# A change to a kernel

A Trainium2 kernel in raw Bass. Each change is traced through the code before it is run; then its result is given, and at the end why.

## The inputs

From the reference program:

~~~python
kernel_name = 'mk_perceiver_d4_seqx_r8_3ca508'
~~~

The reference program's inputs, by name, type and shape:

~~~text
x: float32 [1, 128, 512]
ctx_4096: float32 [1, 2048, 512]
mask_BxSxS2_ff0: float32 [1, 128, 2048]
mask_SxS2_bk0: bool [128, 2048]
mask_1x1xSxS2_ff0: float32 [1, 1, 128, 2048]
L0_xattn_wq: float32 [512, 4096]
L0_xattn_wk: float32 [512, 1024]
L0_xattn_wv: float32 [512, 1024]
L0_xattn_wo: float32 [4096, 512]
L0_attn_Wq: float32 [512, 512]
L0_attn_bq: float32 [512]
L0_attn_Wk: float32 [512, 512]
L0_attn_bk: float32 [512]
L0_attn_Wv: float32 [512, 512]
L0_attn_bv: float32 [512]
L0_attn_Wo: float32 [512, 512]
L0_attn_bo: float32 [512]
L0_ffn_weight: float32 [512, 512]
L0_ffn_bias: float32 [512]
L0_ffn_lora_A: float32 [3, 16, 512]
L0_ffn_lora_B: float32 [3, 512, 16]
L0_ffn_lora_start_indices: int32 [4]
L1_xattn_Wq_w: float32 [512, 512]
L1_xattn_Wq_b: float32 [512]
L1_xattn_Wk_w: float32 [512, 512]
L1_xattn_Wk_b: float32 [512]
L1_xattn_fn_w: float32 [512]
L1_xattn_qn_w: float32 [512]
L1_xattn_kn_w: float32 [512]
L1_attn_q_a_w: float32 [512, 192]
L1_attn_q_a_norm_w: float32 [192]
L1_attn_q_b_w: float32 [192, 6144]
L1_attn_kv_a_w: float32 [512, 128]
L1_attn_kv_a_norm_w: float32 [64]
L1_attn_kv_b_w: float32 [64, 8192]
L1_attn_o_w: float32 [4096, 512]
L1_attn_idx_wq_w: float32 [512, 2048]
L1_attn_idx_wk_w: float32 [512, 128]
L1_attn_idx_weights_w: float32 [512, 16]
L1_ffn_gate_w: float32 [8, 512]
L1_ffn_base_w: float32 [512, 512]
L1_ffn_base_b: float32 [512]
L1_ffn_lora_A: float32 [8, 16, 512]
L1_ffn_lora_B: float32 [8, 512, 16]
L2_xattn_w_q: float32 [512, 512]
L2_xattn_w_k: float32 [128, 512]
L2_xattn_w_v: float32 [128, 512]
L2_xattn_w_out: float32 [512, 512]
L2_attn_w_qa: float32 [512, 192]
L2_attn_g_qa: float32 [192]
L2_attn_w_qb: float32 [192, 6144]
L2_attn_w_kva: float32 [512, 128]
L2_attn_g_kva: float32 [64]
L2_attn_w_kvb: float32 [64, 8192]
L2_attn_w_o: float32 [4096, 512]
L2_ffn_W_org: float32 [512, 512]
L2_ffn_lora_down: float32 [8, 512, 64]
L2_ffn_lora_up: float32 [8, 64, 512]
L2_ffn_lora_keys: float32 [8, 128]
L2_ffn_Wq: float32 [128, 512]
L3_xattn_q_proj_w: float32 [4096, 512]
L3_xattn_k_proj_w: float32 [1024, 512]
L3_xattn_v_proj_w: float32 [1024, 512]
L3_xattn_o_proj_w: float32 [512, 4096]
L3_xattn_q_norm_w: float32 [128]
L3_xattn_k_norm_w: float32 [128]
L3_attn_Wqkv: float32 [512, 384]
L3_attn_bqkv: float32 [384]
L3_attn_Wo: float32 [128, 512]
L3_attn_bo: float32 [512]
L3_ffn_codebooks: float32 [32, 32, 16]
L3_ffn_bias: float32 [512]
L3_ffn_ln_weight: float32 [32]
L3_ffn_codes: int32 [32, 512]
L3_ffn_centroids: int32 [32, 32]
~~~

## The kernel

This version passes the check below. Parts that the changes do not touch are left out, as marked.

~~~python
from contextlib import ExitStack
import numpy as np
import concourse.bass as bass
from concourse import mybir
from concourse.alu_op_type import AluOpType as ALU
ACT = mybir.ActivationFunctionType
AX = mybir.AxisListType
F32 = mybir.dt.float32
F32R = mybir.dt.float32r
I32 = mybir.dt.int32
U8 = mybir.dt.uint8
P = 128
D = 512
CT = D // P
SK = 2048
# ... lines 16 to 20 left out
HG = NH // NG
LOWEST = float(np.finfo(np.float32).min)
class Steps:
    def __init__(self, eng, sem, base=0):
        self.eng, self.sem, self.base, self.n = eng, sem, base, 0
# ... lines 26 to 29 left out
class Memory:
# ... lines 31 to 35 left out
    def take(self, name, shape, dt=F32):
        size = int(np.prod(shape[1:])) * mybir.dt.size(dt)
        size = -(-size // self.ALIGN) * self.ALIGN
        at = self.lent_from
        for lo, hi in sorted(self.taken.values()):
            if at + size <= lo:
                break
            at = max(at, hi)
        assert at + size <= self.end, f"{name} does not fit"
        self.taken[name] = (at, at + size)
        return self.nc.alloc_sbuf_tensor_at(name, shape, dt, offset=at)
# ... lines 47 to 62 left out
        self.keys = None
# ... lines 64 to 66 left out
        sb = self.memory.take
        self.x = sb("x", [P, D])
        self.xn_t = sb("xn_t", [P, CT, P])
        self.ctx_t = None
        self.ident = sb("ident", [P, P])
        self.ones = sb("ones", [P, P])
# ... lines 73 to 76 left out
        self.bank = [ctx.enter_context(nc.psum_tensor(f"bank{i}", [P, 512], F32)) for i in range(8)]
# ... lines 78 to 84 left out
        self.ctx_t = self.memory.take("ctx_t", [P, CT, SK])
# ... lines 86 to 88 left out
        self.ctx_t = None
# ... lines 90 to 94 left out
        self.core, self.name = core, name
# ... lines 96 to 99 left out
    def sb(self, name, shape, dt=F32):
        self.names.append(f"{self.name}_{name}")
        return self.core.memory.take(self.names[-1], shape, dt)
    def sem(self, name):
        s = self.ctx.enter_context(self.core.nc.semaphore(f"{self.name}_{name}"))
        self.sems.append(s)
        return s
# ... lines 107 to 114 left out
class LayerNorm:
    def __init__(self, core, st, bank):
        self.core, self.bank = core, bank
# ... lines 118 to 124 left out
        self.rstd_ready = st.sem("ln_rstd_ready")
# ... lines 126 to 138 stand in the diff
        act.wait_ge(self.var_ready, 1)
# ... lines 140 to 143 left out
    def keep_clock(self, pe):
        for _ in range(8):
            pe.matmul(self.bank[:, 0:P], self.core.ident[:], self.core.ident[:], start=True, stop=True)
# ... lines 147 to 152 left out
def rotary_cross_attention(core, name, wkq, wv, wo, mask, ctx_t, rotary):
# ... lines 154 to 160 left out
    with Stage(core, name) as st:
# ... lines 162 to 168 left out
        w_o = st.sb("w_o", [P, HG, D])
        mask_sb = st.sb("mask", [P, SK])
# ... lines 171 to 180 left out
        def issue(sp):
            sp.dma_start(by_chunk, wv[0]).then_inc(w_v_in, 16)
            sp.dma_start(s_sb[:, :, chunk(0)], ctx_t[:, :, chunk(0)]).then_inc(ctx_in[0], 16)
# ... lines 184 to 186 left out
        norm = LayerNorm(core, st, core.bank[0])
# ... lines 188 to 199 left out
        diag_hi = st.sb("diag_hi", [P, HG * P], F32R)
        diag_lo = st.sb("diag_lo", [P, HG * P], F32R)
# ... lines 202 to 212 left out
        neg_max = st.sb("neg_max", [P, HG])
# ... lines 214 to 242 left out
        s_ready = st.sem("s_ready")
        s_seen = st.sem("s_seen")
        s_read = st.sem("s_read")
        max_ready = st.sem("max_ready")
# ... lines 247 to 253 left out
        diag_ready = st.sem("diag_ready")
# ... lines 255 to 259 left out
        q_bank, wo_bank, rinv_bank, out_bank = core.bank[0], core.bank[1], core.bank[2], core.bank[7]
        ring_bank = lambda n: core.bank[3 + n % 4]
        bits = lambda t: t.bitcast(F32)
        def place(i):
            half, kt = divmod(i, KT)
            return values[half * HG:(half + 1) * HG, :, kt, :].rearrange("g p d -> p g d")
        with nc.Block() as block:
            @block.gpsimd
            def _(pool):
                core.clear_stale(pool)
                def group(g):
                    for n in range(4):
                        at = slice(4 * n, 4 * n + 4)
                        pool.wait_ge(v_hi_kept, g * 4 + n + 1)
                        pool.tensor_tensor(v_lo[:, at, :], v_raw[:, at, :], bits(v_hi[:, at, :]),
                                           ALU.subtract).then_inc(v_ready, 1)
# ... lines 276 to 332 left out
            def _(pe):
# ... lines 334 to 337 left out
                def project_values(i):
                    half, kt = divmod(i, KT)
                    keys = slice(kt * P, (kt + 1) * P)
# ... lines 341 to 440 left out
            def _(act):
# ... lines 442 to 484 left out
                def group(g, first=False, last=False):
# ... lines 486 to 502 left out
                    for n in range(4):
                        at = slice(4 * n, 4 * n + 4)
# ... lines 505 to 621 left out
class ContextValues:
# ... lines 623 to 626 left out
        self.core, self.a = core, a
        self.dram = core.nc.dram_tensor("L3x_values", (NG, P, KT, HD), F32, kind="Internal").ap()
        self.st = st = Stage(core, "L3v")
# ... lines 630 to 635 left out
    def place(self, i):
        half, kt = divmod(i, KT)
# ... lines 638 to 641 left out
    def tensor(self, pe, i, bank, part=0, parts=1):
# ... lines 643 to 663 left out
def normed_cross_attention(core, name, wkq, wv, wo, mask, ctx_t, norm_cols):
# ... lines 665 to 670 left out
    with Stage(core, name) as st:
# ... lines 672 to 675 left out
        w_o = st.sb("w_o", [P, HG, D])
        mask_sb = st.sb("mask", [P, SK])
# ... lines 678 to 701 left out
        norm = LayerNorm(core, st, core.bank[0])
# ... lines 703 to 722 left out
        neg_max = st.sb("neg_max", [P, HG])
# ... lines 724 to 759 left out
        s_ready = st.sem("s_ready")
        s_seen = st.sem("s_seen")
        s_read = st.sem("s_read")
        max_ready = st.sem("max_ready")
# ... lines 764 to 770 left out
        diag_ready = st.sem("diag_ready")
# ... lines 772 to 777 left out
        q_bank, wo_bank, rinv_bank, out_bank = core.bank[0], core.bank[1], core.bank[2], core.bank[7]
        ring_bank = lambda n: core.bank[3 + n % 4]
        bits = lambda t: t.bitcast(F32)
# ... lines 781 to 1183 left out
        self.core, self.a = core, a
        self.load_context = core.hold_context()
        self.st = st = Stage(core, "L1k")
# ... lines 1187 to 1191 left out
        self.row = work.sb("row", [P, D])
# ... lines 1193 to 1200 left out
        sem = work.sem
        self.loaded = sem("loaded")
# ... lines 1203 to 1219 left out
        self.st.ctx = self.work.ctx
# ... lines 1221 to 1291 left out
    def vector(self, dve, kt):
        if kt % 4 == 0 and kt < KT:
            j = kt // 4
            dve.wait_ge(self.rstd_f_ready, j + 1)
        if kt < KT:
            dve.wait_ge(self.proj, kt + 1)
            if kt >= 4:
                dve.wait_ge(self.turned, kt - 3)
            dve.scalar_tensor_tensor(self.raw[:, kt % 4, :], self.core.bank[5 + kt % 2][:],
                                     self.rstd_f[:, kt:kt + 1], self.row[:], ALU.mult,
                                     ALU.add).then_inc(self.biased, 1)
# ... lines 1303 to 1322 left out
def per_token_head_attention(core, name, w_qkvo, rows, a):
    nc = core.nc
    H, E = 32, 16
# ... lines 1326 to 1342 left out
        norm = LayerNorm(core, st, core.bank[0])
        core.keys = keys = ContextKeys(core, a)
        core.values = values = ContextValues(core, a)
# ... lines 1346 to 1508 left out
def adapter_ffn(core, name, w_in_dram, rows, up_dram, adapters, rank, gate=False, starts=None,
                clamp_iota=None):
# ... lines 1511 to 1529 left out
        norm = LayerNorm(core, st, core.bank[0])
# ... lines 1531 to 1634 left out
def mixed_adapter_ffn(core, name, w_dram, keys_dram, up_dram):
    nc = core.nc
    A = 8
    with Stage(core, name) as st:
        w = st.sb("w", [P, CT, 2 * D + P])
        keys = st.sb("keys", [P, A])
# ... lines 1641 to 1647 left out
        norm = LayerNorm(core, st, core.bank[0])
# ... lines 1649 to 1728 left out
        self.core, self.a = core, a
        self.st = st = Stage(core, "L3w")
# ... lines 1731 to 1734 left out
        self.loaded = st.sem("loaded")
# ... lines 1736 to 1764 left out
def single_head_attention(core, name, wqkv, wo, qk_cols, rows, a):
    nc = core.nc
    SCALE = float(HD ** -0.5)
    with Stage(core, name) as st:
        w = st.sb("w", [P, CT, 3 * HD])
        w_o = st.sb("w_o", [P, D])
# ... lines 1771 to 1780 left out
        core.codebook = codebook = CodebookWeights(core, a)
        following = yield issue
        norm = LayerNorm(core, st, core.bank[0])
# ... lines 1784 to 1795 left out
        s_ready = st.sem("s_ready")
# ... lines 1797 to 1870 left out
def codebook_ffn(core, name, rows):
# ... lines 1872 to 1874 left out
    with Stage(core, name) as st:
        bias = st.sb("bias", [P, D + N])
        loaded = st.sem("loaded")
# ... lines 1878 to 1880 left out
        norm = LayerNorm(core, st, core.bank[0])
# ... lines 1882 to 1960 left out
def feature_cross_attention(core, name, a):
    nc = core.nc
    with Stage(core, name) as st:
        w = st.sb("w", [P, CT, D])
        ctx_sb = st.sb("ctx", [P, KT, D])
        row_sb = st.sb("rows", [P, 5, D])
# ... lines 1967 to 1969 left out
        def issue(sp):
            sp.dma_start(w[:], a["L1x_w"][:, :, 0:D]).then_inc(w_in, 16)
            sp.dma_start(row_sb[:].rearrange("p r f -> p (r f)"), a["L1x_rows"].to_broadcast([P, 5 * D])).then_inc(rows_in, 16)
# ... lines 1973 to 1978 left out
        keys, k_t, rstd_f = core.keys, core.keys.k_t, core.keys.rstd_f
        norm = LayerNorm(core, st, core.bank[0])
# ... lines 1981 to 1987 left out
        neg_max = st.sb("neg_max", [P, 1])
# ... lines 1989 to 2001 left out
        s_ready = st.sem("s_ready")
        max_ready = st.sem("max_ready")
# ... lines 2004 to 2010 left out
        with nc.Block() as block:
# ... lines 2012 to 2020 left out
            def _(pe):
# ... lines 2022 to 2034 left out
                for j in range(NC):
# ... lines 2036 to 2040 left out
                    mm.then_inc(s_ready, 1)
# ... lines 2042 to 2058 left out
            def _(act):
# ... lines 2060 to 2068 left out
                act.wait_ge(max_ready, 1)
# ... lines 2070 to 2073 left out
                for j in range(0, NC, 2):
                    act.wait_ge(p_turned, j + 1)
                    for kt in range(4 * j, 4 * j + 4):
                        act.activation(p_t[:, kt, :], core.bank[j][:, (kt % 4) * P:(kt % 4 + 1) * P],
                                       ACT.Copy, scale=rstd_f[:, kt:kt + 1]).then_inc(p_t_act, 1)
            @block.vector
            def _(dve):
# ... lines 2081 to 2092 left out
                for j in range(NC):
                    dve.wait_ge(s_ready, j + 1)
                    steps.then(dve.tensor_reduce(part_max[:, j:j + 1], core.bank[4 + j][:], AX.X, ALU.max))
                dve.tensor_reduce(neg_max[:], part_max[:], AX.X, ALU.max, negate=True).then_inc(max_ready, 1)
# ... lines 2097 to 2105 left out
                steps.then(dve.scalar_tensor_tensor(o_sb[:], core.bank[4][:], r_sum[:, 1:2], row_sb[:, 4, :],
                                                    ALU.mult, ALU.mult))
# ... lines 2108 to 2114 stand in the diff
    LAG = 5
    MASKED = -float(2.0 ** 100)
    POOL_TILES = (0, 1, 2, 4, 5, 6, 8, 9, 10, 14)
    with Stage(core, name) as st:
# ... lines 2119 to 2137 stand in the diff
        q_lo = st.sb("q_lo", [P, HG * P], F32R)
# ... lines 2139 to 2150 stand in the diff
        ctx = core.ctx_t
# ... lines 2152 to 2156 left out
        q_sc = [st.sb(f"q_sc{b}", [P, HG * P], F32R) for b in range(2)]
        st.drop("w")
        k_st.append(st.sb("k_st2", [P, SK], F32R))
        context_in = st.sem("context_in")
        stacks_blank = st.sem("stacks_blank")
        mask_ready = st.sem("mask_ready")
        k_proj = st.sem("k_proj")
        q_proj = st.sem("q_proj")
        v_proj = st.sem("v_proj")
# ... lines 2166 to 2173 stand in the diff
        s_read = st.sem("s_read")
# ... lines 2175 to 2181 stand in the diff
        hi_ready = st.sem("hi_ready")
# ... lines 2183 to 2185 left out
        o_kept = st.sem("o_kept")
        o_in = [st.sem(f"o_in{b}") for b in range(2)]
# ... lines 2188 to 2192 left out
        st_bank = lambda t: core.bank[t % 4]
        s_bank = lambda n: core.bank[4 + n % 2]
        out_bank = lambda g: core.bank[6 + g % 2]
        chunks_at = lambda j: [n for n in range(16) if n * 11 // 16 == j]
        bits = lambda t: t.bitcast(F32)
# ... lines 2198 to 2218 stand in the diff
                        pool.tensor_tensor(p_lo[:, t % 8, :], e_of(t), bits(p_hi[:, t % 8, :]),
                                           ALU.subtract).then_inc(low_pool, 1)
            @block.sync
# ... lines 2222 to 2235 stand in the diff
                        sp.dma_start(o_parts[g * E:(g + 1) * E, i, :],
                                     o_st[g % 2][i * E:(i + 1) * E, :]).then_inc(o_in[g % 2], 16)
# ... lines 2238 to 2263 stand in the diff
            @block.tensor
            def _(pe):
# ... lines 2266 to 2280 left out
                def project_v(n, j):
# ... lines 2282 to 2287 left out
                    if j == 3:
# ... lines 2289 to 2294 stand in the diff
                    if g > 0 or n >= 2:
# ... lines 2296 to 2305 stand in the diff
                        if by_pool(t - 4):
                            pe.wait_ge(exp_done, t - 3)
# ... lines 2308 to 2318 stand in the diff
                        pe.wait_ge(low_pool, pool_count(t + 1))
                    else:
                        pe.wait_ge(low_dve, dve_count(t + 1))
                    if j == 0:
                        pe.wait_ge(v_kept, g + 1)
                        if g >= 2:
                            pe.wait_ge(o_kept, g - 1)
                    for p in (p_hi, p_lo):
                        mm = pe.matmul(out_bank(g)[:], v_st[g % 2][:, j * VW:j * VW + P], p[:, t % 8, :],
                                       start=(j == 0 and p is p_hi), stop=(j == KT - 1 and p is p_lo))
                    mm.then_inc(pv_done, 1)
                for n in range(2):
# ... lines 2331 to 2343 stand in the diff
                        turned_score(g, j)
                    if g + 1 < NG:
# ... lines 2346 to 2352 stand in the diff
                    pe.wait_ge(o_scaled, h + 1)
                    mm = pe.matmul(core.bank[1][:], o_parts[:, 0, h * P:(h + 1) * P], w_o[:, h, :], start=(h == 0),
                                   stop=(h == HG - 1))
                mm.then_inc(out_ready, 1)
# ... lines 2357 to 2362 stand in the diff
                act.wait_ge(q_proj, 1)
                act.activation(q_hi[:], core.bank[5][:], ACT.Copy, scale=float(E ** -0.5)).then_inc(hi_kept, 1)
                for n in range(4):
                    act.wait_ge(v_proj, n + 1)
                    act.activation(v_hi[:, 4 * n:4 * n + 4, :], v_bank(n)[:].rearrange("p (k d) -> p k d", k=4),
                                   ACT.Copy).then_inc(hi_kept, 1)
# ... lines 2369 to 2380 stand in the diff
                        act.wait_ge(low_pool, pool_count(t) - 3)
                    act.activation(e_of(t), st_bank(t)[:], ACT.Exp).then_inc(exp_done, 1)
                def round_p(t):
# ... lines 2384 to 2386 left out
                    act.activation(p_hi[:, t % 8, :], e_of(t), ACT.Copy).then_inc(hi_ready, 1)
                keep_max(0)
                for t in range(NG * KT):
                    g, j = t // KT, t % KT
                    if j == 14 and g + 1 < NG:
                        keep_max(g + 1)
# ... lines 2393 to 2397 left out
                round_p(NG * KT - 1)
# ... lines 2399 to 2407 stand in the diff
                    dve.tensor_tensor(k_lo[:, at], k_bank(n)[:], bits(k_hi[:, at]), ALU.subtract).then_inc(lo_kept, 1)
# ... lines 2409 to 2416 stand in the diff
                    dve.tensor_tensor(v_lo[:, at, :], v_bank(n)[:].rearrange("p (k d) -> p k d", k=4),
                                      bits(v_hi[:, at, :]), ALU.subtract).then_inc(lo_kept, 1)
                def take_max(g, n):
                    h, c = n // NC, n % NC
                    dve.wait_ge(s_ready, g * 16 + n + 1)
# ... lines 2422 to 2425 left out
                    dve.tensor_tensor_reduce(junk[:, n % 2, :], s_bank(n)[:], bits(mask_sb[:, c * 512:(c + 1) * 512]), 1.0,
                                             LOWEST, ALU.add, ALU.max, part_max[:, h, c:c + 1]).then_inc(s_read, 1)
# ... lines 2428 to 2441 stand in the diff
                    to = v_st[g % 2][:, 0:KT * VW].rearrange("p (k d) -> p k d", d=VW)
                    for half, v in enumerate((v_hi, v_lo)):
                        copy = dve.tensor_copy(to[:, :, half * E:(half + 1) * E], bits(v[:, :, g * E:(g + 1) * E]))
                    copy.then_inc(v_kept, 1)
                def low_half(t):
                    if 0 <= t < NG * KT and not by_pool(t):
                        dve.wait_ge(hi_ready, t + 1)
                        dve.tensor_tensor(p_lo[:, t % 8, :], e_of(t), bits(p_hi[:, t % 8, :]),
                                          ALU.subtract).then_inc(low_dve, 1)
                split_v(0)
                split_v(1)
                for n in range(16):
                    take_max(0, n)
                    if n == 10:
# ... lines 2456 to 2462 stand in the diff
                for t in range(NG * KT + 2):
                    g, j = t // KT, t % KT
                    if g + 1 < NG:
                        for n in chunks_at(j):
# ... lines 2467 to 2475 stand in the diff
                for b in range(2):
                    dve.wait_ge(o_in[b], 48 * (NG // 2))
                steps.then(dve.tensor_tensor(o_parts[:, 0, :], o_parts[:, 0, :], o_parts[:, 1, :], ALU.add))
                for h in range(HG):
                    at = slice(h * P, (h + 1) * P)
                    steps.then(dve.reciprocal(o_parts[:, 2, at], o_parts[:, 2, at]))
                    dve.tensor_tensor(o_parts[:, 0, at], o_parts[:, 0, at], o_parts[:, 2, at],
# ... lines 2483 to 2485 left out
def latent_attention(core, name, a, causal, eps_inside):
    nc = core.nc
    QR, KR, RD = 192, 64, 64
# ... lines 2489 to 2492 left out
    with Stage(core, name) as st:
        w_a = st.sb("w_a", [P, CT, QR + KR + RD])
        row_sb = st.sb("rows", [P, QR + KR])
        rot = st.sb("rot", [P, 2, RD])
        masked = st.sb("mask", [P, P])
# ... lines 2498 to 2504 stand in the diff
        o_in = [st.sem(f"o_in{b}") for b in range(2)]
        def issue(sp):
            sp.dma_start(w_a[:], a["w_a"]).then_inc(w_a_in, 16)
            sp.dma_start(row_sb[:], a["rows"].to_broadcast([P, QR + KR])).then_inc(rows_in, 16)
            sp.dma_start(rot[:], a["rot"]).then_inc(rows_in, 16)
            sp.dma_start(masked[:], a["causal"]).then_inc(rows_in, 16)
            for b in range(2):
# ... lines 2512 to 2519 stand in the diff
        rstd = st.sb("rstd", [P, 2])
# ... lines 2521 to 2532 left out
        neg_max = st.sb("neg_max", [P, HG])
# ... lines 2534 to 2561 left out
        s_ready = st.sem("s_ready")
        s_masked = st.sem("s_masked")
        max_ready = st.sem("max_ready")
# ... lines 2565 to 2578 left out
        bits = lambda t: t.bitcast(F32)
# ... lines 2580 to 2582 left out
        with nc.Block() as block:
            @block.gpsimd
            def _(pool):
# ... lines 2586 to 2589 left out
                def split_low(g, b):
                    for h in range(HG):
                        pool.wait_ge(wo_hi_ready, g * 4 + h + 1)
                        pool.tensor_tensor(wo_lo[b][:, h, :], w_o[b][:, h, :], bits(wo_hi[b][:, h, :]),
                                           ALU.subtract).then_inc(wo_lo_ready, 1)
                split_low(0, 0)
                split_low(1, 1)
                with pool.Fori(1, NG // 2) as i:
                    for b in range(2):
# ... lines 2599 to 2604 stand in the diff
                def load_projections(n, b):
                    sp.wait_ge(absorbed, n - 1)
# ... lines 2607 to 2610 left out
                def load_output(n, b):
                    sp.wait_ge(wo_lo_ready, n * 4 - 4)
                    sp.dma_start(w_o[b][:], a["o"][n]).then_inc(o_in[b], 16)
# ... lines 2614 to 2622 left out
            def _(pe):
# ... lines 2624 to 2639 left out
                pe.transpose(banks[1][:, 3 * P:4 * P], kc[:, 1, :], core.ident[:]).then_inc(lat_turned, 1)
# ... lines 2641 to 2675 left out
                def score(g):
# ... lines 2677 to 2682 left out
                    mm.then_inc(s_ready, 1)
# ... lines 2684 to 2735 left out
            def _(act):
# ... lines 2737 to 2770 left out
                def step(g, b, i, before=True, this=True, after=True, further=True):
# ... lines 2772 to 2776 left out
                    if this:
                        act.wait_ge(max_ready, g + 1)
# ... lines 2779 to 2783 left out
                    if before:
# ... lines 2785 to 2787 left out
                        act.activation(o_hi[:], per_head(banks[7]), ACT.Copy).then_inc(o_hi_ready, 1)
# ... lines 2789 to 2805 left out
            def _(dve):
# ... lines 2807 to 2817 left out
                half = RD // 2
# ... lines 2819 to 2833 left out
                def keep_rotary(g, used=True):
# ... lines 2835 to 2842 left out
                    for odd in range(2):
                        to = slice(1 - odd, HG, 2)
# ... lines 2845 to 2850 left out
                def keep_turned(g, used=True):
                    dve.wait_ge(pe_turned, g + 1)
                    if used:
                        dve.wait_ge(s_ready, g)
                    for odd in range(2):
                        rows = slice((1 - odd) * RD, (2 - odd) * RD)
# ... lines 2857 to 2859 left out
                def keep_absorbed(g):
                    dve.wait_ge(absorbed, g + 1)
                    for odd in range(2):
                        rows = slice(odd * RD, (odd + 1) * RD)
                        copy = dve.tensor_copy(qk_t[rows, odd:HG:2, :], per_head(banks[1])[rows, odd:HG:2, :])
                    copy.then_inc(qk_copied, 1)
                def step(g, b, before=True, this=True, after=True):
                    if this:
                        dve.wait_ge(s_ready, g + 1)
# ... lines 2869 to 2875 left out
                        dve.tensor_reduce(neg_max[:], s_sb[b][:], AX.X, ALU.max, negate=True).then_inc(max_ready, 1)
                    if after:
                        keep_rotary(g + 1)
                    if before:
                        dve.wait_ge(o_hi_ready, g)
                        dve.tensor_tensor(o_lo[:], per_head(banks[7]), bits(o_hi[:]), ALU.subtract).then_inc(o_lo_ready, 1)
# ... lines 2882 to 2904 left out
STAGE_OF = {
    "L0x": lambda core, name, a: rotary_cross_attention(
        core, name, a["L0x_kq"], a["L0x_v"], a["L0x_o"], a["L0x_mask"], a["ctx_t"],
# ... lines 2908 to 2912 left out
                                             gate=True, clamp_iota=a["iota8"]),
# ... lines 2914 to 2920 stand in the diff
                                                       a["L3a_rows"], a),
    "L3f": lambda core, name, a: codebook_ffn(core, name, a["L3f_rows"]),
    "L3x": lambda core, name, a: normed_cross_attention(
        core, name, a["L3x_kq"], a["L3x_v"], a["L3x_o"], a["L3x_mask"], a["ctx_t"], a["L3x_cols"]),
}
STAGES = ("L0x", "L0a", "L0f", "L1x", "L1a", "L1f", "L2x", "L2a", "L2f", "L3x", "L3a", "L3f")
def load_start(core, a, following):
    nc = core.nc
    with Stage(core, "start") as st:
        loaded = st.sem("loaded")
        with nc.Block() as block:
            @block.sync
            def _(sp):
                sp.dma_start(core.x[:], a["x"]).then_inc(loaded, 16)
                sp.dma_start(core.ident[:], a["ident"]).then_inc(loaded, 16)
                following(sp)
                sp.wait_ge(loaded, 32)
# ... lines 2938 to 2965 left out
        core = Core(nc, ctx)
# ... lines 2967 to 2984 left out
        per_group.append(by_feature(np.concatenate(cols, axis=1)))
# ... lines 2986 to 2988 left out
    return np.arange(positions, dtype=np.float32)[:, None] * inv[None, :]
def layouts(i):
# ... lines 2991 to 3009 left out
    row = lambda *parts: np.concatenate(parts)[None, :]
# ... lines 3011 to 3045 left out
    a["latent_rot"] = np.stack([np.concatenate([cos, cos], 1), np.concatenate([-sin, sin], 1)], axis=1)
    a["causal"] = np.triu(np.full((P, P), LOWEST, f), 1)
    halves = np.r_[0:64:2, 1:64:2]
# ... lines 3049 to 3051 left out
    a.update(latent_layouts("L2a", i["L2_attn_w_qa"], i["L2_attn_w_kva"], i["L2_attn_g_qa"],
                            i["L2_attn_g_kva"], i["L2_attn_w_qb"], i["L2_attn_w_kvb"], i["L2_attn_w_o"],
                            np.arange(64)))
    q_by_place = i["L2_xattn_w_q"].reshape(NG, HG, 16, D).transpose(1, 0, 2, 3).reshape(D, D)
# ... lines 3056 to 3062 stand in the diff
    q_b = q_b.reshape(192, NG, HG, 192).transpose(1, 0, 2, 3)
    q_b = np.concatenate([q_b[..., :128].reshape(NG, 192, 512), q_b[..., 128:][..., order].reshape(NG, 192, 256)], 2)
# ... lines 3065 to 3067 left out
    return {f"{name}_w": by_feature(np.concatenate([q_a, kv_a], axis=1)),
            f"{name}_rows": np.concatenate([g_q, g_kv])[None, :],
            f"{name}_hi": q_b[:, :128], f"{name}_lo": np.concatenate([q_b[:, 128:], vb], axis=2),
            f"{name}_kb": np.concatenate([kb, kb], axis=3),
# ... lines 3072 to 3083 left out
~~~

## The check

Each version is built for the chip and then run in the instruction-level simulator with its race detector on. The run must end, and the outputs must be finite and agree with the reference within bounds. A version can fail by a data race, a semaphore race, a deadlock, NaN or inf, wrong values, a read of memory that it has not written, or a refusal by the build. The simulator fills memory that was never written with NaN and refuses most reads of bytes that still belong to an earlier tile. The race detector takes semaphore waits and drains, with what follows from them, as order. Queue order serves between TensorE's matmuls and transposes, except in the row-tile case below; on another engine it does not order a compute instruction's write after an earlier compute instruction's read, whatever the distance. It also counts as data races, when nothing orders them, two engines on one PSUM bank and 32-partition quadrant, reads included; two matmuls from different row tiles of one tiling mode into one bank and quadrant; and two Pool instructions in which different Q7 cores both read or both write the same 16 partitions, the cores being counted from each operand's start partition. A wait on an engine's compute instruction covers its earlier compute instructions. Most reads of SBUF or PSUM bytes last written under another tensor's name are refused, padding included.

## Change 1, to the kernel above

~~~diff
--- before.py
+++ after.py
@@ -126,13 +126,15 @@
         self.xn_ready = st.sem("ln_xn_ready")
         self.turned = st.sem("ln_turned")
         self.ready = st.sem("ln_ready")
-    def vector(self, dve):
+    def vector(self, dve, meanwhile=None):
         core, steps = self.core, Steps(dve, self.own)
         steps.then(dve.bn_stats(self.stats[:], core.x[:]))
         dve.bn_aggr(self.mean_var[:], self.stats[:]).then_inc(self.var_ready, 1)
         dve.wait_ge(self.rstd_ready, 1)
         dve.tensor_scalar(self.xn[:], core.x[:], self.mean_var[:, 0:1], self.small[:, 1:2], ALU.subtract,
                           ALU.mult).then_inc(self.xn_ready, 1)
+        if meanwhile is not None:
+            meanwhile()
         dve.wait_ge(self.turned, 1)
         dve.tensor_copy(core.xn_t[:], self.bank[:].rearrange("p (c q) -> p c q", c=CT)).then_inc(self.ready, 1)
     def scalar(self, act):
@@ -2108,7 +2110,7 @@
                 dve.tensor_tensor(core.x[:], core.x[:], o_sb[:], ALU.add)
     core.end_with_last(keys.st)
     core.keys = None
-def narrow_cross_attention(core, name, w_dram, w_out, mask_u8, ident_4, ctx_t):
+def narrow_cross_attention(core, name, w_dram, w_out, mask_u8, ctx_t):
     nc = core.nc
     E = 16
     VW = 64
@@ -2119,19 +2121,19 @@
         w = st.sb("w", [P, CT, 2 * P + D])
         w_o = st.sb("w_o", [P, CT, D])
         mask_b = st.sb("mask_b", [P, SK], U8)
-        ident_in = st.sb("ident_in", [P, HG * P])
         w_in = st.sem("w_in")
         mask_in = st.sem("mask_in")
         def issue(sp):
             sp.dma_start(w[:], w_dram).then_inc(w_in, 16)
             sp.dma_start(mask_b[:], mask_u8).then_inc(mask_in, 16)
-            sp.dma_start(ident_in[:], ident_4).then_inc(mask_in, 16)
             sp.dma_start(w_o[:], w_out).then_inc(w_in, 16)
         following = yield issue
         load_context = core.hold_context()
         norm = LayerNorm(core, st, core.bank[0])
         mask_sb = st.sb("mask", [P, SK], F32R)
-        idents = st.sb("idents", [P, HG * P], F32R)
+        ident_r = st.sb("ident_r", [P, P], F32R)
+        row_hi = st.sb("row_hi", [P, P], F32R)
+        row_lo = st.sb("row_lo", [P, P], F32R)
         k_hi = st.sb("k_hi", [P, SK], F32R)
         k_lo = st.sb("k_lo", [P, SK], F32R)
         q_hi = st.sb("q_hi", [P, HG * P], F32R)
@@ -2139,12 +2141,16 @@
         v_hi = st.sb("v_hi", [P, KT, P], F32R)
         v_lo = st.sb("v_lo", [P, KT, P], F32R)
         k_st = [st.sb(f"k_st{b}", [P, SK], F32R) for b in range(2)]
+        k_first = [st.sb(f"k_first{b}", [P, SK], F32R) for b in range(2)]
         q_st = [st.sb(f"q_st{b}", [P, HG * P], F32R) for b in range(2)]
         v_st = [st.sb(f"v_st{b}", [P, (KT + 1) * VW], F32R) for b in range(2)]
         junk = st.sb("junk", [P, 2, 512])
         part_max = st.sb("part_max", [P, HG, NC])
         neg_max = st.sb("neg_max", [P, HG])
-        diag = st.sb("diag", [P, HG, P])
+        max_hi = st.sb("max_hi", [P, HG], F32R)
+        max_lo = st.sb("max_lo", [P, HG])
+        diag_hi = st.sb("diag_hi", [P, HG, P], F32R)
+        diag_lo = st.sb("diag_lo", [P, HG, P], F32R)
         o_st = [st.sb(f"o_st{b}", [VW, HG * P]) for b in range(2)]
         o_parts = st.sb("o_parts", [P, 3, HG * P])
         e_t = st.sb("e_t", [P, 4, HG * P])
@@ -2166,8 +2172,11 @@
         hi_kept = st.sem("hi_kept")
         lo_kept = st.sem("lo_kept")
         k_in = [st.sem(f"k_in{b}") for b in range(3)]
+        k_first_in = [st.sem(f"k_first_in{b}") for b in range(2)]
+        keys_blank = st.sem("keys_blank")
+        mask_moved = st.sem("mask_moved")
+        mask_copied = st.sem("mask_copied")
         q_sc_in = [st.sem(f"q_sc_in{b}") for b in range(2)]
-        q_st_in = [st.sem(f"q_st_in{b}") for b in range(2)]
         v_kept = st.sem("v_kept")
         s_ready = st.sem("s_ready")
         s_seen = st.sem("s_seen")
@@ -2175,7 +2184,6 @@
         max_ready = st.sem("max_ready")
         diag_ready = st.sem("diag_ready")
         m_ready = st.sem("m_ready")
-        m_hi_kept = st.sem("m_hi_kept")
         m_kept = st.sem("m_kept")
         st_ready = st.sem("st_ready")
         exp_done = st.sem("exp_done")
@@ -2198,21 +2206,30 @@
         by_pool = lambda t: t % KT in POOL_TILES
         pool_count = lambda t: sum(by_pool(i) for i in range(t))
         dve_count = lambda t: t - pool_count(t)
+        by_half = lambda t: t.rearrange("p (a h q) -> p a h q", a=2, h=HG)
+        by_head = lambda t: t.rearrange("p (h a q) -> p a h q", a=2, h=HG)
         e_of = lambda t: e_t[:, pool_count(t) % 4, :] if by_pool(t) else st_bank(t)[:]
         with nc.Block() as block:
             @block.gpsimd
             def _(pool):
                 core.clear_stale(pool)
                 for b in range(2):
-                    pool.memset(bits(k_st[b][:]), 1.0 / 32)
-                    pool.memset(bits(q_st[b][:]), 0.0)
+                    pool.memset(bits(k_st[b][:]), 1.0).then_inc(keys_blank, 1)
+                for b in range(2):
+                    pool.memset(bits(k_first[b][:]), 1.0).then_inc(keys_blank, 1)
+                for row, at in ((row_hi, 48), (row_lo, 49)):
+                    pool.memset(bits(row[:, 0:at]), 0.0)
+                    pool.memset(bits(row[:, at:at + 1]), 1.0)
+                    pool.memset(bits(row[:, at + 1:P]), 0.0)
+                pool.tensor_tensor(ident_r[:], core.ident[:], core.ones[:], ALU.mult)
+                for b in range(2):
                     pool.memset(bits(v_st[b][:]), 1.0)
                 pool.wait_ge(mask_ready, 1)
                 pool.wait_ge(norm.ready, 1)
                 pool.memset(bits(q_sc[0][:]), 0.0)
                 pool.memset(bits(q_sc[1][:]), 0.0).then_inc(stacks_blank, 1)
                 pool.wait_ge(v_proj, 4)
-                pool.memset(bits(k_st[2][:]), 1.0 / 32).then_inc(stacks_blank, 1)
+                pool.memset(bits(k_st[2][:]), 1.0).then_inc(stacks_blank, 1)
                 for t in range(NG * KT):
                     if by_pool(t):
                         pool.wait_ge(hi_ready, t + 1)
@@ -2222,14 +2239,14 @@
             def _(sp):
                 if load_context:
                     sp.dma_start(ctx[:], ctx_t).then_inc(context_in, 16)
-                def load_k(g):
+                def load_k(g, to, loaded):
                     for i, k in enumerate((k_hi, k_lo, k_hi)):
-                        sp.dma_start(bits(k_st[g % 3][i * E:(i + 1) * E, :]),
-                                     bits(k[g * E:(g + 1) * E, :])).then_inc(k_in[g % 3], 16)
-                def load_q(g, to, loaded):
+                        sp.dma_start(bits(to[i * E:(i + 1) * E, :]),
+                                     bits(k[g * E:(g + 1) * E, :])).then_inc(loaded, 16)
+                def load_q(g):
                     for i, q in enumerate((q_hi, q_hi, q_lo)):
-                        sp.dma_start(bits(to[g % 2][i * E:(i + 1) * E, :]),
-                                     bits(q[g * E:(g + 1) * E, :])).then_inc(loaded[g % 2], 16)
+                        sp.dma_start(bits(q_sc[g % 2][i * E:(i + 1) * E, :]),
+                                     bits(q[g * E:(g + 1) * E, :])).then_inc(q_sc_in[g % 2], 16)
                 def load_output(g):
                     sp.wait_ge(o_kept, g + 1)
                     for i in range(3):
@@ -2238,26 +2255,26 @@
                 sp.wait_ge(stacks_blank, 1)
                 sp.wait_ge(hi_kept, NC)
                 sp.wait_ge(lo_kept, NC)
-                load_k(0)
+                load_k(0, k_st[0], k_in[0])
                 sp.wait_ge(hi_kept, NC + 1)
                 sp.wait_ge(lo_kept, NC + 1)
-                load_q(0, q_sc, q_sc_in)
-                load_q(0, q_st, q_st_in)
-                load_k(1)
-                load_q(1, q_sc, q_sc_in)
-                load_q(1, q_st, q_st_in)
+                load_q(0)
+                load_k(0, k_first[0], k_first_in[0])
+                load_k(1, k_st[1], k_in[1])
+                load_q(1)
+                load_k(1, k_first[1], k_first_in[1])
                 following(sp)
                 sp.wait_ge(stacks_blank, 2)
-                load_k(2)
-                sp.wait_ge(s_ready, 16)
-                load_q(2, q_sc, q_sc_in)
+                load_k(2, k_st[2], k_in[2])
+                sp.wait_ge(m_ready, 1)
+                load_q(2)
                 for g in range(NG):
                     sp.wait_ge(st_ready, (g + 1) * KT)
                     if g + 3 < NG:
-                        load_k(g + 3)
-                        load_q(g + 3, q_sc, q_sc_in)
+                        load_k(g + 3, k_st[g % 3], k_in[g % 3])
+                        load_q(g + 3)
                     if g + 2 < NG:
-                        load_q(g + 2, q_st, q_st_in)
+                        load_k(g + 2, k_first[g % 2], k_first_in[g % 2])
                     if g > 0:
                         load_output(g - 1)
                 load_output(NG - 1)
@@ -2289,6 +2306,8 @@
                         mm.then_inc(v_proj, 1)
                 def score(g, n):
                     h, c = n // NC, n % NC
+                    if n == 0 and g < 3:
+                        pe.wait_ge(mask_copied, 4 + g // 2)
                     if n == 0:
                         pe.wait_ge(k_in[g % 3], 48 * (g // 3 + 1))
                         pe.wait_ge(q_sc_in[g % 2], 48 * (g // 2 + 1))
@@ -2296,10 +2315,13 @@
                         pe.wait_ge(s_read, g * 16 + n - 1)
                     pe.matmul(s_bank(n)[:], q_sc[g % 2][:, h * P:(h + 1) * P], k_st[g % 3][:, c * 512:(c + 1) * 512],
                               start=True, stop=True).then_inc(s_ready, 1)
-                def spread_max(g):
-                    pe.wait_ge(diag_ready, g + 1)
-                    pe.matmul(core.bank[4][:], core.ones[:], diag[:].rearrange("p h q -> p (h q)"),
-                              start=True, stop=True).then_inc(m_ready, 1)
+                def stack_queries(g):
+                    pe.matmul(core.bank[4][:], ident_r[:], q_sc[g % 2][:], start=True, stop=False)
+                    pe.wait_ge(diag_ready, g * 2 + 2)
+                    for row, diag in ((row_hi, diag_hi), (row_lo, diag_lo)):
+                        mm = pe.matmul(core.bank[4][:], row[:], diag[:].rearrange("p h q -> p (h q)"),
+                                       start=False, stop=(row is row_lo))
+                    mm.then_inc(m_ready, 1)
                 def turned_score(g, j):
                     t = g * KT + j
                     if t >= 4:
@@ -2308,11 +2330,13 @@
                         else:
                             pe.wait_ge(low_dve, dve_count(t - 3))
                     if j == 0:
-                        pe.wait_ge(q_st_in[g % 2], 48 * (g // 2 + 1))
+                        pe.wait_ge(k_first_in[g % 2], 48 * (g // 2 + 1))
                         pe.wait_ge(m_kept, g + 1)
-                    keys = slice(j * P, (j + 1) * P)
-                    pe.matmul(st_bank(t)[:], k_st[g % 3][:, keys], q_st[g % 2][:], start=True, stop=False)
-                    pe.matmul(st_bank(t)[:], mask_sb[:, keys], idents[:], start=False, stop=True).then_inc(st_ready, 1)
+                    for a, k in enumerate((k_first[g % 2], k_st[g % 3])):
+                        half = slice(a * 256, (a + 1) * 256)
+                        mm = pe.matmul(st_bank(t)[:, half], k[:, j * P:(j + 1) * P], q_st[g % 2][:, half],
+                                       start=True, stop=True)
+                    mm.then_inc(st_ready, 1)
                 def weigh(t):
                     g, j = t // KT, t % KT
                     if by_pool(t):
@@ -2331,13 +2355,14 @@
                     for j in range(4):
                         project_v(n, j)
                 pe.wait_ge(lo_kept, NC + 1)
+                pe.wait_ge(stacks_blank, 1)
                 for n in range(16):
                     score(0, n)
                     if n % 2:
                         project_v(2 + n // 8, n // 2 % 4)
-                spread_max(0)
+                stack_queries(0)
                 pe.wait_ge(lo_kept, 2 * NC + 1)
-                pe.wait_ge(mask_ready, 2)
+                pe.wait_ge(mask_moved, 2)
                 for t in range(NG * KT + LAG):
                     g, j = t // KT, t % KT
                     if g < NG:
@@ -2346,7 +2371,7 @@
                         for n in chunks_at(j):
                             score(g + 1, n)
                         if j == 13:
-                            spread_max(g + 1)
+                            stack_queries(g + 1)
                     if t >= LAG:
                         weigh(t - LAG)
                 for h in range(HG):
@@ -2357,6 +2382,10 @@
             @block.scalar
             def _(act):
                 norm.scalar(act)
+                act.wait_ge(mask_ready, 1)
+                act.wait_ge(keys_blank, 4)
+                for b in range(2):
+                    act.activation(k_first[b][64:128, :], bits(mask_sb[0:64, :]), ACT.Copy).then_inc(mask_moved, 1)
                 for n in range(NC):
                     act.wait_ge(k_proj, n + 1)
                     act.activation(k_hi[:, n * 512:(n + 1) * 512], k_bank(n)[:], ACT.Copy).then_inc(hi_kept, 1)
@@ -2369,12 +2398,13 @@
                 act.wait_ge(stacks_blank, 1)
                 def keep_max(g):
                     act.wait_ge(m_ready, g + 1)
-                    act.activation(q_st[g % 2][64:128, :], core.bank[4][64:128, :], ACT.Copy).then_inc(m_hi_kept, 1)
+                    act.activation(by_half(q_st[g % 2][0:64, :]), by_head(core.bank[4][0:64, :]),
+                                   ACT.Copy).then_inc(m_kept, 1)
                 def keep_output(g):
                     act.wait_ge(pv_done, (g + 1) * KT)
                     if g >= 2:
                         act.wait_ge(o_in[g % 2], 48 * (g // 2))
-                    act.activation(o_st[g % 2][:], out_bank(g)[0:VW, :], ACT.Copy).then_inc(o_kept, 1)
+                    act.activation(by_head(o_st[g % 2][:]), by_half(out_bank(g)[0:VW, :]), ACT.Copy).then_inc(o_kept, 1)
                 def exponential(t):
                     act.wait_ge(st_ready, t + 1)
                     if by_pool(t) and pool_count(t) >= 4:
@@ -2399,9 +2429,20 @@
                 keep_output(NG - 1)
             @block.vector
             def _(dve):
-                norm.vector(dve)
-                dve.wait_ge(mask_in, 32)
+                dve.wait_ge(mask_in, 16)
                 dve.tensor_scalar(mask_sb[:], mask_b[:], 1.0, -MASKED, ALU.subtract, ALU.mult).then_inc(mask_ready, 1)
+                def copy_mask(b):
+                    dve.tensor_copy(k_st[b][64:128, :], bits(mask_sb[64:128, :])).then_inc(mask_copied, 1)
+                def fill_stacks():
+                    dve.wait_ge(keys_blank, 2)
+                    dve.wait_ge(mask_ready, 1)
+                    copy_mask(0)
+                    copy_mask(1)
+                    for b in range(2):
+                        dve.tensor_copy(q_st[b][64:128, :].rearrange("p (n q) -> p n q", n=2 * HG),
+                                        core.ident[64:128, 64:128].unsqueeze(1).to_broadcast([64, 2 * HG, 64])
+                                        ).then_inc(mask_copied, 1)
+                norm.vector(dve, fill_stacks)
                 for n in range(NC):
                     dve.wait_ge(hi_kept, n + 1)
                     at = slice(n * 512, (n + 1) * 512)
@@ -2409,8 +2450,7 @@
                 dve.wait_ge(hi_kept, NC + 1)
                 dve.scalar_tensor_tensor(q_lo[:], core.bank[5][:], float(E ** -0.5), bits(q_hi[:]), ALU.mult,
                                          ALU.subtract).then_inc(lo_kept, 1)
-                dve.tensor_copy(idents[:], ident_in[:]).then_inc(mask_ready, 1)
-                dve.wait_ge(mask_ready, 2)
+                dve.wait_ge(mask_ready, 1)
                 def split_v(n):
                     dve.wait_ge(hi_kept, NC + 2 + n)
                     at = slice(4 * n, 4 * n + 4)
@@ -2428,14 +2468,14 @@
                 def take_row_max(g):
                     dve.wait_ge(s_read, g * 16 + 16)
                     dve.tensor_reduce(neg_max[:], part_max[:], AX.X, ALU.max, negate=True).then_inc(max_ready, 1)
-                    dve.wait_ge(max_ready, g + 1)
-                    dve.tensor_tensor(diag[:], core.ident[:].unsqueeze(1).to_broadcast([P, HG, P]),
-                                      neg_max[:].unsqueeze(2).to_broadcast([P, HG, P]), ALU.mult).then_inc(diag_ready, 1)
-                def keep_max(g):
-                    dve.wait_ge(m_hi_kept, g + 1)
-                    rows = slice(96, 128)
-                    dve.tensor_tensor(q_st[g % 2][rows, :], core.bank[4][rows, :], bits(q_st[g % 2][rows, :]),
-                                      ALU.subtract).then_inc(m_kept, 1)
+                    dve.wait_ge(max_ready, g * 3 + 1)
+                    dve.tensor_copy(max_hi[:], neg_max[:]).then_inc(max_ready, 1)
+                    dve.wait_ge(max_ready, g * 3 + 2)
+                    dve.tensor_tensor(max_lo[:], neg_max[:], bits(max_hi[:]), ALU.subtract).then_inc(max_ready, 1)
+                    dve.wait_ge(max_ready, g * 3 + 3)
+                    for diag, part in ((diag_hi, bits(max_hi[:])), (diag_lo, max_lo[:])):
+                        dve.tensor_tensor(diag[:], core.ident[:].unsqueeze(1).to_broadcast([P, HG, P]),
+                                          part.unsqueeze(2).to_broadcast([P, HG, P]), ALU.mult).then_inc(diag_ready, 1)
                 def keep_v(g):
                     if g >= 2:
                         dve.wait_ge(pv_done, (g - 1) * KT)
@@ -2456,7 +2496,6 @@
                         split_v(2)
                 take_row_max(0)
                 split_v(3)
-                keep_max(0)
                 dve.wait_ge(lo_kept, 2 * NC + 1)
                 dve.wait_ge(stacks_blank, 1)
                 keep_v(0)
@@ -2467,9 +2506,10 @@
                             take_max(g + 1, n)
                         if j == 11:
                             take_row_max(g + 1)
-                        if j == 14:
-                            keep_max(g + 1)
                     low_half(t - 2)
+                    if t == 2:
+                        dve.wait_ge(stacks_blank, 2)
+                        copy_mask(2)
                     if g + 1 < NG and j == 15:
                         keep_v(g + 1)
                 steps = Steps(dve, own)
@@ -2498,7 +2538,6 @@
         w_hi = [st.sb(f"w_hi{b}", [P, QW]) for b in range(2)]
         w_lo = [st.sb(f"w_lo{b}", [P, QW + HG * HD]) for b in range(2)]
         w_kb = [st.sb(f"w_kb{b}", [P, HG, P]) for b in range(2)]
-        w_o = [st.sb(f"w_o{b}", [P, HG, D]) for b in range(2)]
         w_a_in = st.sem("w_a_in")
         rows_in = st.sem("rows_in")
         w_in = [st.sem(f"w_in{b}") for b in range(2)]
@@ -2512,8 +2551,8 @@
                 sp.dma_start(w_hi[b][:], a["hi"][b]).then_inc(w_in[b], 16)
                 sp.dma_start(w_lo[b][0:LO, :], a["lo"][b]).then_inc(w_in[b], 16)
                 sp.dma_start(w_kb[b][:], a["kb"][b]).then_inc(w_in[b], 16)
-                sp.dma_start(w_o[b][:], a["o"][b]).then_inc(o_in[b], 16)
         following = yield issue
+        w_o = [st.sb(f"w_o{b}", [P, HG, D]) for b in range(2)]
         norm = LayerNorm(core, st, core.bank[0])
         junk = st.sb("junk", [P, QR])
         sumsq = st.sb("sumsq", [P, 2])
@@ -2599,6 +2638,8 @@
                         split_low(i * 2 + b, b)
             @block.sync
             def _(sp):
+                for b in range(2):
+                    sp.dma_start(w_o[b][:], a["o"][b]).then_inc(o_in[b], 16)
                 following(sp)
                 for i in tiles:
                     values.store(sp, i)
@@ -2914,7 +2955,7 @@
     "L1x": lambda core, name, a: feature_cross_attention(core, name, a),
     "L1a": lambda core, name, a: latent_attention(core, name, latent_inputs(a, "L1a"), True, True),
     "L2x": lambda core, name, a: narrow_cross_attention(core, name, a["L2x_w"], a["L2x_o"], a["L2x_mask"],
-                                                        a["ident_4"], a["ctx_t"]),
+                                                        a["ctx_t"]),
     "L2a": lambda core, name, a: latent_attention(core, name, latent_inputs(a, "L2a"), False, False),
     "L2f": lambda core, name, a: mixed_adapter_ffn(core, name, a["L2f_w"], a["L2f_keys"], a["L2f_up"]),
     "L3a": lambda core, name, a: single_head_attention(core, name, a["L3a_w"], a["L3a_o"], a["L3a_cols"],
@@ -3056,7 +3097,6 @@
     a["L2x_w"] = beside(i["L2_xattn_w_k"].T, i["L2_xattn_w_v"].T, q_by_place.T)
     a["L2x_o"] = i["L2_xattn_w_out"].T.reshape(NG, HG, 16, D).transpose(0, 2, 1, 3).reshape(P, HG, D)
     a["L2x_mask"] = i["mask_SxS2_bk0"]
-    a["ident_4"] = np.tile(a["ident"], (1, HG))
     return a
 def latent_layouts(name, q_a, kv_a, g_q, g_kv, q_b, kv_b, o, order):
     kv_a = np.concatenate([kv_a[:, :64], kv_a[:, 64:][:, order]], axis=1)
~~~

### Trace

1. The hunks in order.
- `LayerNorm.vector` gains a `meanwhile` hook between `xn_ready` and the `turned` wait.
- `ident_4`, `ident_in` and `idents` go. `ident_r`, `row_hi`, `row_lo`, `k_first[2]`, `max_hi`, `max_lo`, `diag_hi` and `diag_lo` come.
- Semaphores `k_first_in`, `keys_blank`, `mask_moved` and `mask_copied` come; `q_st_in` and `m_hi_kept` go.
- Pool memsets the new buffers and builds `ident_r`. SP loads keys into `k_st` and `k_first`, and queries only into `q_sc`.
- PE: `spread_max` becomes `stack_queries` on bank 4, and `turned_score` becomes two half-bank matmuls.
- ACT moves mask rows into `k_first`, rearranges in `keep_max` and undoes that in `keep_output`.
- DVE fills mask and identity rows, splits the max into high and low, and drops its `keep_max`.
- In `latent_attention` the `w_o` tiles are taken after `yield issue` and loaded by the stage's own SP block. The host side loses `ident_4`.

2. Layout first. `q_st` is stored as (a h q) with a=2, h=4, q=64, and bank 4 is read as (h a q), so both views are [64, 2, 4, 64]. Half a=0 uses `k_first`, whose rows 64..127 hold mask rows 0..63; a=1 uses `k_st`, whose rows 64..127 hold mask rows 64..127. The `q_st` rows 64..127 are eight 64x64 identities, so column (a,h,q) picks mask row 64a+q. `keep_output` writes through `by_head` from `by_half`, which restores the order. The values agree.

3. The max. `row_hi` has ones only in column 48, so its matmul puts the sum over k of `diag_hi[k, :]`, one neg-max per column, into output row 48. `row_lo` does the same for row 49. `q_sc` rows 48 to 127 are zeroed, and key rows 48 and 49 are 1.0 from the memsets, so st = qk - max + mask. In `score`, the mask rows meet zeros in `q_sc`, and 0 times a finite 2^100 is 0. The old 1/32 weights went with the old 32-row blocks. This closes.

4. Who writes the new operands before PE reads them? `row_hi`, `row_lo` and `ident_r` come from Pool ahead of `stacks_blank` 1, and PE now has `pe.wait_ge(stacks_blank, 1)` before the first score. `k_first` rows 64..127 come from ACT after `keys_blank` 4 and `mask_ready` 1, and PE waits `mask_moved` 2. The `k_st` and `q_st` fills reach `mask_copied` 4 before `score(0, 0)`, and 5 for g=2 by `4 + g // 2`. Closed.

5. Could these waits cycle? DVE makes the mask after `mask_in` 16 only. `fill_stacks` needs `keys_blank` 2, which Pool raises before any of its printed waits. Pool then waits `mask_ready` 1 and `norm.ready`, both from DVE. `mask_in` now has one DMA, so 16 is its full count. `copy_mask(2)` waits `stacks_blank` 2 at t=2; Pool raises it after `v_proj` 4, which PE reaches during the g=0 scores. No cycle appears in the printed lines.

6. DMA reuse. `load_q(2)` overwrites `q_sc[0]` after `m_ready` 1, so after the scores of group 0 and its stacking. `load_q(g + 3)` follows `st_ready` (g+1)*16, and `stack_queries(g+1)` is issued at j=13, before tile 15's matmul. `load_k(g + 2, k_first[g % 2], ...)` follows the last read of that buffer. The counts `48 * (g // 2 + 1)` match three DMAs per load. Closed.

7. Bank 4 is the next place. `s_bank = lambda n: core.bank[4 + n % 2]` gives bank 4 to even n. Old `spread_max` put `pe.wait_ge(diag_ready, g + 1)` ahead of its write. The new body begins with `pe.matmul(core.bank[4][:], ident_r[:], q_sc[g % 2][:], start=True, stop=False)` and only afterwards has `pe.wait_ge(diag_ready, g * 2 + 2)`. What orders that first matmul after DVE's read of chunk 14?

8. Run for g=0. `score(0, 14)` writes bank 4 and raises `s_ready` to 15. `score(0, 15)` waits `s_read` >= 0*16 + 15 - 1 = 14, which covers `take_max` of n=0..13 only, then writes bank 5. Next comes `project_v(3, 3)`, then `stack_queries(0)`, whose first matmul goes straight to bank 4. DVE meanwhile runs `take_max(0, 14)`: it waits `s_ready` 15 and reads `s_bank(14)[:]`, bank 4, in `tensor_tensor_reduce`, raising `s_read` to 15. No PE wait for 15 is printed before the write.

9. Could a wait inside `project_v` cover it? Part of its body is left out. At n=15 it runs the j=3 step of block 3, and its visible end only raises `v_proj`. DVE work after `take_max(0, 14)` is `take_max(0, 15)`, `take_row_max(0)` and `split_v(3)`. Of these, `split_v(3)` needs `v_proj` 4 by way of ACT, which this very step raises, so `project_v(3, 3)` could not wait for it. The DVE split of value block 2 comes at n=10, before chunk 14. A wait there for the bank's earlier occupant therefore would not order chunk 14's read.

10. The later groups. `chunks_at` puts n=14 at j=154//16=9 and n=15 at j=10; stacking is at j=13. At t = 16g+12 PE runs `weigh` of tile 16g+7, which is not in `POOL_TILES`, so it waits `low_dve` for that tile. DVE issues `low_half` of it in iteration j=9, after `take_max(g+1, 14)`. That wait covers the bank 4 read, so groups 1 onward are ordered; only group 0 lacks it.

11. Does the overlap count? The matmul overwrites all 128 partitions and 512 columns that DVE is reading. The Trainium skill's PSUM page says that a TensorE write and a VectorE read of one bank and quadrant at once raise a collision and give wrong reads, and that the hardware neither arbitrates nor stalls. The check also counts an unordered pair as a race.

12. The remaining places. `neg_max`, `max_hi` and `max_lo` chain through `max_ready` g*3+1..3. Reuse of `diag_hi` in the next group follows `s_ready`, which PE raises after the previous stacking. ACT's `keep_max` reads bank 4 and raises `m_kept`, which PE awaits at j=0 before the next `score(g+1, 0)`. ACT and DVE write disjoint halves of `q_st`. For `w_o` in `latent_attention`, the DMA still raises `o_in[b]`. The space total cannot be formed, since many allocations are left out.

13. Ranking: the bank 4 write in `stack_queries(0)` lacks any ordering after `take_max(0, 14)`, and the missing edge holds for every schedule. No build refusal or cycle was found ahead of it. The forecast is a data race between TensorE's write and VectorE's read on bank 4.

Verdict before the run: it fails with a data race (chance of passing: 5 in 100).

### Result

The version failed with a data race.

~~~text
PsumBankConflict: PSUM bank conflict (core 0): DVE READ(bank4) and the earlier PE WRITE(bank4) both use PSUM bank 4, partitions 0-31, and nothing orders them: the earlier instruction is PE instruction #2981 and engine DVE is only synchronized with PE instructions through #2975.
Prior Instruction I-5655 :  PE Matmult out=[dt.float32@bank4_set:[[512, 128], [1, 512]]] in=[dt.float32r@L2x_q_sc0_5176_set:[[512, 128], [1, 512]], dt.float32r@L2x_ident_r_5146_set:[[128, 128], [1, 128]]] start_tensor_calc=True stop_tensor_calc=False tile_size=(128, 128) tile_position=(0, 0) 
Current Instruction I-7610 : DVE TENSOR_TENSOR_REDUCE_ADD_MAX out=[dt.float32@L2x_junk_5163_set:[[1024, 128], [1, 512]], dt.float32@L2x_part_max_5164_set+14:[[16, 128], [1, 1]]] in=[dt.float32@bank4_set:[[512, 128], [1, 512]], dt.float32@L2x_mask_5145_set+1024:[[2048, 128], [1, 512]], -340282346638528860000000000000000000000, 1] isa_opcode=174 verify=True op_name=TENSOR_TENSOR_REDUCE_ADD_MAX rd1_en=True subdim=0 shape=CustomDveShape.TTSS imm2=0.0 row=1 perf_max=0 stateful=False 
~~~

## Trying a fix

Steps 7 and 8 found it: PE #2981 is the `ident_r` matmul of `stack_queries(0)`. The DVE read is chunk 14, as `part_max` offset 14 and mask offset 1024 show. That matmul needs `s_read` at g * 16 + 15 first; this wait leaves its early start before `diag_ready`.

~~~diff
--- before.py
+++ after.py
@@ -2317,4 +2317,5 @@
                               start=True, stop=True).then_inc(s_ready, 1)
                 def stack_queries(g):
+                    pe.wait_ge(s_read, g * 16 + 15)
                     pe.matmul(core.bank[4][:], ident_r[:], q_sc[g % 2][:], start=True, stop=False)
                     pe.wait_ge(diag_ready, g * 2 + 2)
~~~

The fifteenth increment of a group's `s_read` belongs to chunk 14, so bank 4 has been read before PE overwrites it. Chunk 15 uses bank 5 and needs no such wait. DVE reaches that count from scores already issued, so no cycle arises; later groups were already ordered. No tile or semaphore is added. The remaining risk is a second fault in the many left-out lines, such as tile placement or the `w_o` loads. Chance of passing: 80 in 100.

The patched version passed the check.

The run confirms that the wait orders `stack_queries(0)` after the read of chunk 14; the patched version was not run on a chip. The patch cures the fault: for group 0 it supplies the missing order, and for later groups it repeats an order that `low_dve` already gave. It gives up only the overlap with that read and keeps the identity matmul ahead of `diag_ready`. By the code, the same wait in `score(g, 15)` would also serve, but would hold back chunk 15 (not run).

## Why change 1 failed

The deciding rule, from the check, is that two engines on one bank and quadrant need an order. Before the change, `spread_max` put its `diag_ready` wait ahead of its only matmul, and `diag_ready` is raised in `take_row_max`, after its wait for all sixteen reads of the group. The Trainium skill's PSUM page agrees with the rule: on hardware the results can be wrong when the two accesses overlap (not run).

The trace in hindsight. The forecast was right. Steps 7 and 8 decided it and hold. Step 9 reasoned about left-out lines of `project_v`; the message settles that no wait there supplied the order. Step 10 holds on recount: tile 16g+7 is outside `POOL_TILES`, and its `low_half` follows `take_max(g+1, 14)`.

To carry over. When a wait is moved behind a newly added instruction on a PSUM bank, check that something else orders that instruction against every other engine's accesses, reads included, to the same bank and 32-partition quadrant, in the first pass of the loop as well as in the later ones.
